# Two attention-and-MLP transformer blocks over eight 16×16 token images

A Trainium2 kernel in raw Bass, and a series of changes to it. Each change is traced through the code, then its result is given.

The kernel keeps all eight images of 256 tokens in `X` and runs two layers over them, each with an attention phase and an MLP phase that the semaphore `phase` separates. Every engine has its own instruction stream, and named semaphores per phase, counted up once or several times per image, order the streams against each other. In an MLP phase the vector engine computes the layer-norm statistics, gpsimd turns them into `rstd` in `inv_std`, the tensor engine transposes the tokens into PSUM bank 7, and `split_high` and `split_low` read that bank on the scalar and vector engines. `hidden` fills banks 0 to 3, the scalar engine applies Gelu, `down` fills bank 6, and the vector engine adds `XB`, which gpsimd prepared in `residual_bias`. In the last phase the sum goes to one of two buffers `Y[i % 2]`, and the sync engine stores it to `out` piece by piece.

## The inputs

The reference program's inputs, by name, type and shape:

~~~text
x: float32 [8, 16, 16, 192]
L0_conv_rope_2d: float32 [1, 16, 16, 16]
L0_conv_ln1_g: float32 [192]
L0_conv_ln1_b: float32 [192]
L0_conv_w_qkv: float32 [576, 192]
L0_conv_b_qkv: float32 [576]
L0_conv_w_proj: float32 [192, 192]
L0_conv_b_proj: float32 [192]
L0_conv_gamma_1: float32 [192]
L0_conv_ln2_g: float32 [192]
L0_conv_ln2_b: float32 [192]
L0_conv_w_fc1: float32 [768, 192]
L0_conv_b_fc1: float32 [768]
L0_conv_w_fc2: float32 [192, 768]
L0_conv_b_fc2: float32 [192]
L0_conv_gamma_2: float32 [192]
L1_conv_ln1_w: float32 [192]
L1_conv_ln1_b: float32 [192]
L1_conv_qkv_w: float32 [192, 576]
L1_conv_qkv_b: float32 [576]
L1_conv_proj_w: float32 [192, 192]
L1_conv_proj_b: float32 [192]
L1_conv_rel_pos_h: float32 [27, 16]
L1_conv_rel_pos_w: float32 [27, 16]
L1_conv_ln2_w: float32 [192]
L1_conv_ln2_b: float32 [192]
L1_conv_fc1_w: float32 [192, 768]
L1_conv_fc1_b: float32 [768]
L1_conv_fc2_w: float32 [768, 192]
L1_conv_fc2_b: float32 [192]
~~~

## The kernel

This version passes the check below. Parts that the changes do not touch are left out, as marked.

~~~python
from contextlib import ExitStack
from types import SimpleNamespace
import concourse.bass as bass
from concourse import mybir
ALU = mybir.AluOpType
ACT = mybir.ActivationFunctionType
AX = mybir.AxisListType.X
F32 = mybir.dt.float32
F32R = mybir.dt.float32r
I32 = mybir.dt.int32
B, H, W, C = 8, 16, 16, 192
NH, HD = 12, 16
WS = 14
NT = H * W
NM = WS * WS
NE = NT - NM
CH = NM // 2
NV = 4
NK = NT + NV
EK = NE + NV
ND = NM + 2 * EK
SB = NM + EK
F = 4 * C
MT = F // 128
PAIRS = NH // 2
NG = 2 * WS + 1
E0 = NM - 128
HP = 96
BIG = 1.0e30
EPS1 = (1e-6, 1e-5)
KSCALE = float(HD) ** -0.5
KQ_ACT, KQ_DVE = "act", "dve"
KQ_ENGINE = (
    {"k0": KQ_ACT, "k1": KQ_DVE, "k2": KQ_ACT, "q0": KQ_DVE, "q1": KQ_ACT, "q2": KQ_ACT},
    {"k0": KQ_ACT, "k1": KQ_DVE, "k2": KQ_ACT, "q0": KQ_DVE, "q1": KQ_ACT, "q2": KQ_ACT,
     "q3": KQ_DVE, "q4": KQ_ACT, "q5": KQ_ACT},
)
def build(nc, x, rope_cos, rope_sin, layers, consts, out):
    ctx = ExitStack()
    with ctx:
        def sb(name, shape, dt=F32):
            return ctx.enter_context(nc.sbuf_tensor(name, shape, dt))
        def sem(name):
            return ctx.enter_context(nc.semaphore(name))
        ps = ctx.enter_context(nc.psum_tensor("ps", [128, 8, 512], F32))
        S_BANK, ST_BANK, O_BANK, MISC = 0, 2, 4, 6
        X = sb("X", [128, 2 * B, C])
        XB = sb("XB", [128, 2, C])
# ... lines 49 to 54 left out
        XH = sb("XH", [128, 2, ND], F32R)
        XL = sb("XL", [128, ND], F32R)
        WQ = sb("WQ", [128, 4, 3 * C], F32R)
        WF = [sb(f"WF{l}", [128, 4, F], F32R) for l in range(2)]
        WP = [sb(f"WP{l}", [HP, 2, C]) for l in range(2)]
# ... lines 60 to 81 left out
        QK = sb("QK", [128, 2, 2 * C])
        QKab = sb("QKab", [128, 4, 2 * C])
        QKa, QKb = QKab[:, 0:2, :], QKab[:, 2:4, :]
        QS = sb("QS", [128, 2, NH, 128], F32R)
        QS0 = QS[:, :, 0:PAIRS, :].rearrange("p t m (s d) -> p t (m s) d", s=2)
        KS = sb("KS", [128, 2, NH, 64], F32R)
        QT = [sb(f"QT{p}", [128, NH, NT], F32R) for p in range(2)]
        KM = [sb(f"KM{p}", [128, NH, NK], F32R) for p in range(2)]
        V01 = [sb(f"V01{p}", [CH, 2, NH, 32]) for p in range(2)]
        VE = [sb(f"VE{p}", [128, PAIRS, 64]) for p in range(2)]
# ... lines 92 to 94 left out
        PT = PTb[0:CH, :].rearrange("p (s n) -> p s n", s=4)
        EL = sb("EL", [128, NH, EK])
        PE_ = sb("PE_", [128, NH, EK])
        PET = [sb(f"PET{p}", [128, PAIRS, NE]) for p in range(2)]
        OT = sb("OT", [128, 3, NT])
        rden = sb("rden", [128, 2, NH])
        ON = sb("ON", [128, 2, C])
        ONT = sb("ONT", [HP, 2, NT])
        rawf = raw[:].rearrange("p r n -> p (r n)")
        nG = 4 * NH * NG
        G = rawf[:, 0:nG].rearrange("p (a h j) -> p a h j", a=4, h=NH)
        QF = rawf[0:HP, nG:nG + 2 * NT].rearrange("p (f t) -> p f t", f=2)
        at = nG + 2 * NT
        DX = rawf[:, at:at + 2 * NH * WS].rearrange("p (a h j) -> p a h j", a=2, h=NH)
        at += 2 * NH * WS
        Mx = rawf[:, at:at + 4 * NH].rearrange("p (k a h) -> p k a h", k=2, a=2)
        SX = rawf[:, at + 4 * NH:at + 8 * NH].rearrange("p (k a h) -> p k a h", k=2, a=2)
        at += 8 * NH
        Mr = rawf[:, at:at + 3 * NH].rearrange("p (h r) -> p h r", r=3)
        Wr = rawf[:, at + 3 * NH:at + 6 * NH].rearrange("p (h r) -> p h r", r=3)
        KB = EL[0:4, :, :]
        GT = [PTb[:, 0:MT * NT].rearrange("p (m t) -> p m t", m=MT),
              QKab[:].rearrange("p a n -> p (a n)").rearrange("p (m t) -> p m t", m=MT)]
        Y = [OT[:].rearrange("p k t -> p (k t)")[:, 2 * C * p:2 * C * p + 2 * C].rearrange("p (t c) -> p t c", t=2)
             for p in range(2)]
        def events(prefix, names):
            return SimpleNamespace(**{n: sem(f"{prefix}_{n}") for n in names.split()})
        ATT = ("stats aggr veps rstd xn xT xh xl xd qkmm qk vmm v01 ve "
               "t1 t2 qkr hi lo kqT kq_act kq_dve "
               "smm mneg esub mTmm mT eexp eTmm pet "
               "stmm pexp av ave ot oTmm rden on onTmm ont proj xb x1")
        REL = "qfT qf gmm g sh rmax rsub rexp rsum rmul qrel ew"
        E = [events("a0", ATT), events("a1", ATT + " " + REL)]
        M = [events(f"m{l}", "stats aggr veps rstd xn xT xh xl f1 gelu f2 xb y") for l in range(2)]
        x_in, c_in = sem("x_in"), sem("c_in")
        store = [sem(f"store{p}") for p in range(2)]
        w_in = [sem(f"w_in{l}") for l in range(2)]
        ready_setup = sem("ready_setup")
        s_dve, s_pe = sem("s_dve"), sem("s_pe")
        phase = sem("phase")
        def prep_uses(l):
            rel = ["qf", "g0", "g1", "g2", "g3"] if l else []
            return ["x", "qk0", "qk1", "v01", "ve"] + rel + list(KQ_ENGINE[l])
        def turns(l):
            order = [(u, 0) for u in prep_uses(l)] + [(u, 0) for u in ("m", "e0", "e1")]
            for i in range(B):
# ... lines 141 to 143 left out
                if i + 1 < B:
                    order += [(u, i + 1) for u in ("m", "e0", "e1")]
            return order
        ORDER = [turns(l) for l in range(2)]
        TURN = [{u: n for n, u in enumerate(o)} for o in ORDER]
        def kq_count(l, u, i):
            mine = [n for n, e in KQ_ENGINE[l].items() if e == KQ_ENGINE[l][u]]
            return len(mine) * i + mine.index(u) + 1
        def misc_emptied(l, u, i):
            e = E[l]
            if u in KQ_ENGINE[l]:
                return (e.kq_act if KQ_ENGINE[l][u] == KQ_ACT else e.kq_dve), kq_count(l, u, i)
            if u[0] == "g":
                return e.g, 4 * i + int(u[1]) + 1
# ... lines 158 to 163 left out
        def misc(l, u, i):
            return ps[:, MISC + TURN[l][u, i] % 2, :]
        def wait_misc_free(pe, l, u, i):
            n = TURN[l][u, i]
            if n >= 2:
                s, v = misc_emptied(l, *ORDER[l][n - 2])
                pe.wait_ge(s, v)
        def evacuate(l, i, which, copy, eng, done):
            e, p = E[l], i % 2
            names = list(KQ_ENGINE[l])
            if i >= 2:
                eng.wait_ge(e.stmm, NH * (i - 1))
            for n, u in enumerate(names):
                if KQ_ENGINE[l][u] != which:
                    continue
                eng.wait_ge(e.kqT, len(names) * i + n + 1)
                bank = misc(l, u, i).rearrange("p (m t) -> p m t", m=2)
                j = int(u[1])
                if u[0] == "q":
                    copy(QT[p][:, 2 * j:2 * j + 2, :], bank).then_inc(done, 1)
                else:
                    odd = slice(64, 128) if l == 0 else slice(0, 64)
                    copy(KM[p][0:64, 4 * j:4 * j + 3:2, 0:NT], bank[0:64])
                    copy(KM[p][odd, 4 * j + 1:4 * j + 4:2, 0:NT], bank[64:128]).then_inc(done, 1)
        def heads(ap, n=NH):
            return ap.rearrange("p (h d) -> p h d", h=n)
        block = ctx.enter_context(nc.Block())
        PIECES = [
# ... lines 192 to 197 left out
        ]
        def piece_dram(t, b0, b1, rows, cols):
            return t[b0:b1, rows[0]:rows[1], cols[0]:cols[1], :].rearrange("b h w c -> h w b c")
        def piece_size(rows, cols):
            return (rows[1] - rows[0]) * (cols[1] - cols[0])
        @block.sync
        def _(sp):
            n_x = 0
            for b0 in range(B):
                for t, p0, rows, cols in PIECES:
                    n = piece_size(rows, cols)
                    sp.dma_start(X[p0:p0 + n, 2 * b0 + t, :], x[b0, rows[0]:rows[1], cols[0]:cols[1], :])\
                        .then_inc(x_in, 16)
                if b0 == 0:
                    for dst, src in ((ident[:], consts["ident"]), (padq[:], consts["padq"]),
                                     (padk[:], consts["padk"]), (cos_t[:], rope_cos), (sin_t[:], rope_sin),
                                     (vcon[:], consts["vcon"]), (kvirt[:], consts["kvirt"]),
                                     (hot[64:128, :], consts["hot"]), (shm[:], consts["shm"]),
                                     (Rbd[:], layers[1].rbd), (gam[:, 0, :], layers[0].gamma1),
                                     (gam[:, 1, :], layers[0].gamma2)):
                        sp.dma_start(dst, src).then_inc(c_in, 16)
            for i in range(B):
                sp.wait_ge(M[1].y, i + 1)
                for t, p0, rows, cols in PIECES:
                    n = piece_size(rows, cols)
                    sp.dma_start(out[i, rows[0]:rows[1], cols[0]:cols[1], :], Y[i % 2][p0:p0 + n, t, :])\
                        .then_inc(store[i % 2], 16)
            for p in range(2):
                sp.wait_ge(store[p], 16 * len(PIECES) * B // 2)
        N_CONST = 12 * 16
        def weight_loads(q, l):
            ly = layers[l]
            if l == 1:
                q.wait_ge(s_dve, setup_count("raw", 0))
                q.wait_ge(s_pe, 1)
            for dst, src in ((raw[:, 0, 0:3 * C], ly.wqkv[0:128, :]), (raw[0:64, 1, 0:3 * C], ly.wqkv[128:C, :]),
                             (raw[64:128, 1, 0:3 * C], ly.wqkv[128:C, :]),
                             (raw[:, 0, 3 * C:], ly.w1[0:128, :]), (raw[0:64, 1, 3 * C:], ly.w1[128:C, :]),
                             (raw[64:128, 1, 3 * C:], ly.w1[128:C, :]),
                             (lnp[:], ly.ln),
                             (WP[l][:], ly.wproj), (W2[l][:], ly.w2),
                             (b_qkv[l][:], ly.bqkv), (b_v0[l][:], ly.bqkv[:, C:]), (b_p[l][:], ly.bproj),
                             (b_2[l][:], ly.b2), (b_1[l][:], ly.b1)):
                q.dma_start(dst, src).then_inc(w_in[l], 16)
        N_W = 14 * 16
        SETUP_DVE = ["consts"] + [f"{n}{l}" for l in range(2) for n in ("lnbw", "raw", "bias")] + ["bare1"]
        def setup_count(name, l):
            return SETUP_DVE.index(name if l is None else f"{name}{l}") + 1
        @block.vector
        def _(dve):
            v = nc.vector
            def chain(ins, count=[0]):
                count[0] += 1
                ins.then_inc(ready_setup, 1)
                dve.wait_ge(ready_setup, count[0])
# ... lines 253 to 264 left out
            for p in range(2):
                chain(v.memset(V01[p][:, :, :, HD:HD + 1], 1.0))
            dve.wait_ge(c_in, N_CONST)
            for t in range(2):
                v.tensor_copy(QS0[:, t, :, 48:64], padq[:, t:t + 1, :].broadcast_to([128, NH, 16]))
# ... lines 270 to 276 left out
            def weights(l):
# ... lines 278 to 301 left out
                chain(v.tensor_scalar(b_v0[l][:, 0:C], b_v0[l][:, 0:C], KSCALE, None, ALU.mult))
                v.tensor_tensor(b_1[l][:], ps[:, 4, 2 * C:2 * C + MT], b_1[l][:], ALU.add).then_inc(s_dve, 1)
            def virtual_values(l):
                for p in range(2):
                    for k in range(2):
# ... lines 307 to 309 left out
                        chain(v.tensor_copy(VE[p][:, :, 32 * k + HD:32 * k + HD + 1],
                                      vcon[:, l, k, 1:2].unsqueeze(1).broadcast_to([128, PAIRS, 1])))
            def layer_norm(e, i, mlp):
                for t in range(2):
                    last = v.bn_stats(stats[:, t, :], X[:, 2 * i + t, :])
                last.then_inc(e.stats, 1)
                dve.wait_ge(e.stats, i + 1)
                if i >= 1:
                    dve.wait_ge(e.veps, i)
                for t in range(2):
                    last = v.bn_aggr(mv[:, t, :], stats[:, t, :])
                last.then_inc(e.aggr, 1)
                dve.wait_ge(e.rstd, i + 1)
                if i >= 1:
                    dve.wait_ge(e.xT, i)
                for t in range(2):
                    for dst, c0 in ((xn[:, t, 0:C], 0), (xn[:, t, C:C + 64], 128)):
                        last = v.tensor_scalar(dst, X[:, 2 * i + t, c0:C], mv[:, t, 0:1], rstd[:, t:t + 1],
                                               ALU.subtract, ALU.mult)
                last.then_inc(e.xn, 1)
            def split_low(e, i, bank):
                dve.wait_ge(e.xh, i + 1)
                v.tensor_tensor(XL[:, 0:NT], bank[:, 0:NT], XH[:, 0, 0:NT].bitcast(F32), ALU.subtract)
                v.tensor_tensor(XH[64:128, 1, 0:NT], bank[64:128, NT:2 * NT], XH[64:128, 1, 0:NT].bitcast(F32),
                                ALU.subtract).then_inc(e.xl, 1)
            def prep(l, i):
                e, p = E[l], i % 2
# ... lines 337 to 373 left out
                if l == 0:
                    dve.wait_ge(e.t1, i + 1)
                    dve.wait_ge(e.t2, 2 * i + 2)
                    v.tensor_tensor(QKa, QKa, QKb, ALU.add).then_inc(e.qkr, 1)
                    src, qs = QKa, QS0
                else:
                    src, qs = QK, QS
                    relative(i)
                dve.wait_ge(e.hi, i + 1)
                for t in range(2):
                    v.tensor_tensor(qs[:, t, :, 16:32], heads(src[:, t, 0:C]), qs[:, t, :, 0:16].bitcast(F32), ALU.subtract)
                    last = v.tensor_tensor(KS[:, t, :, 32:48], heads(src[:, t, C:]), KS[:, t, :, 0:16].bitcast(F32),
                                           ALU.subtract)
                    if l == 1:
                        last = v.tensor_tensor(
                            qs[:, t, :, 96:96 + 2 * WS].rearrange("p h (a j) -> p a h j", a=2),
                            G[:, 2 * t:2 * t + 2, :, 0:WS],
                            qs[:, t, :, 64:64 + 2 * WS].bitcast(F32).rearrange("p h (a j) -> p a h j", a=2), ALU.subtract)
                if l == 1:
                    last = v.tensor_tensor(qs[:, 1, :, 124:127], Mr, qs[:, 1, :, 92:95].bitcast(F32), ALU.subtract)
                last.then_inc(e.lo, 1)
                evacuate(l, i, KQ_DVE, v.tensor_copy, dve, e.kq_dve)
            def relative(i):
                e = E[1]
                n = 6 * i
                dve.wait_ge(e.g, 4 * i + 4)
                for k, (s, w) in enumerate(((8, 21), (4, 17), (2, 15), (1, WS))):
                    if k:
                        dve.wait_ge(e.sh, 4 * i + k)
                    v.copy_predicated(G[:, :, :, 0:w], shm[:, :, k:k + 1].unsqueeze(2).broadcast_to([128, 4, NH, w]),
                                      G[:, :, :, s:s + w]).then_inc(e.sh, 1)
                dve.wait_ge(e.sh, 4 * i + 4)
                T1 = G[:, 2:4, :, 0:WS]
                v.tensor_reduce(Mx[:, 0, :, :], T1[:, :, :, 0:2], AX, ALU.max)
                v.tensor_reduce(Mx[:, 1, :, :], T1[:, :, :, 2:WS], AX, ALU.max).then_inc(e.rmax, 1)
                dve.wait_ge(e.rmax, i + 1)
                for k, (a, b) in enumerate(((0, 2), (2, WS))):
                    last = v.tensor_tensor(DX[:, :, :, a:b], T1[:, :, :, a:b],
                                           Mx[:, k, :, :].unsqueeze(3).broadcast_to([128, 2, NH, b - a]), ALU.subtract)
                for r, (a, b) in enumerate(((1, 1), (0, 1), (1, 0))):
                    last = v.tensor_tensor(Mr[:, :, r], Mx[:, a, 0, :], Mx[:, b, 1, :], ALU.add)
                last.then_inc(e.rsub, 1)
                dve.wait_ge(e.rsub, i + 1)
                if i >= 1:
                    dve.wait_ge(e.kqT, len(KQ_ENGINE[1]) * i)
                v.tensor_copy(QS[:, 1, :, 92:95], Mr).then_inc(e.qrel, 1)
                dve.wait_ge(e.rexp, i + 1)
                v.tensor_reduce(SX[:, 0, :, :], DX[:, :, :, 0:2], AX, ALU.add)
                v.tensor_reduce(SX[:, 1, :, :], DX[:, :, :, 2:WS], AX, ALU.add).then_inc(e.rsum, 1)
                dve.wait_ge(e.rsum, i + 1)
                for r, (a, b) in enumerate(((1, 1), (0, 1), (1, 0))):
                    last = v.tensor_tensor(Wr[:, :, r], SX[:, a, 0, :], SX[:, b, 1, :], ALU.mult)
                last.then_inc(e.rmul, 1)
                dve.wait_ge(e.qrel, i + 1)
            def head_max(l, i, h):
                e = E[l]
                dve.wait_ge(e.smm, NH * i + h + 1)
                if i >= 1 and h == 0:
                    dve.wait_ge(e.mTmm, i)
                bank = ps[:, S_BANK + h % 2, :]
                v.tensor_reduce(mneg[:, 0, h:h + 1], bank[:, 0:NM], AX, ALU.max, negate=True)
                v.tensor_reduce(mneg[:, 1, h:h + 1], bank[:, NM:NM + SB], AX, ALU.max, negate=True)\
                    .then_inc(e.mneg, 1)
            def edge_sub(l, i, h):
                e = E[l]
                dve.wait_ge(e.mneg, NH * i + h + 1)
                if i >= 1 and h == 0:
                    dve.wait_ge(e.eexp, i)
                bank = ps[:, S_BANK + h % 2, :]
                v.tensor_scalar(EL[:, h, :], bank[:, 2 * NM:2 * NM + EK], mneg[:, 1, h:h + 1], None, ALU.add)\
                    .then_inc(e.esub, 1)
            def normalise(l, i, t):
# ... lines 446 to 452 left out
                v.tensor_tensor(heads(ON[:, t, :]), o[:, :, 0:HD],
                                rden[:, t, :].unsqueeze(2).broadcast_to([128, NH, HD]), ALU.mult).then_inc(e.on, 1)
            def residual(l, i):
                e = E[l]
                dve.wait_ge(e.proj, i + 1)
                dve.wait_ge(e.xb, i + 1)
                v.tensor_tensor(X[:, 2 * i:2 * i + 2, :], misc(l, "pr", i)[:, 0:2 * C].rearrange("p (t c) -> p t c", t=2),
                                XB[:], ALU.add).then_inc(e.x1, 1)
            def edge_weights(i):
                e = E[1]
                dve.wait_ge(e.eexp, i + 1)
                v.tensor_tensor(PE_[:, :, NE:NE + 3], PE_[:, :, NE:NE + 3], Wr, ALU.mult).then_inc(e.ew, 1)
            def attention(l):
                def scores(i, after):
                    for h in range(NH):
                        head_max(l, i, h)
                        if h:
                            edge_sub(l, i, h - 1)
                        if after is not None:
                            if h == 4:
                                normalise(l, after, 0)
                                normalise(l, after, 1)
                            if h == 9:
                                residual(l, after)
                    edge_sub(l, i, NH - 1)
                    if l:
                        edge_weights(i)
                layer_norm(E[l], 0, False)
                prep(l, 0)
                layer_norm(E[l], 1, False)
                scores(0, None)
                for i in range(B):
                    if i + 1 < B:
                        prep(l, i + 1)
                        if i + 2 < B:
                            layer_norm(E[l], i + 2, False)
                        scores(i + 1, i)
                    else:
                        normalise(l, i, 0)
                        normalise(l, i, 1)
                        residual(l, i)
            def mlp(l):
                m = M[l]
                layer_norm(m, 0, True)
                split_low(m, 0, ps[:, 7, :])
                layer_norm(m, 1, True)
                for i in range(B):
                    if i + 1 < B:
                        split_low(m, i + 1, ps[:, 7, :])
                    if i + 2 < B:
                        layer_norm(m, i + 2, True)
                    dve.wait_ge(m.f2, i + 1)
                    dve.wait_ge(m.xb, i + 1)
                    o = ps[:, 6, 0:2 * C].rearrange("p (t c) -> p t c", t=2)
                    if l == 0:
                        v.tensor_tensor(X[:, 2 * i:2 * i + 2, :], o, XB[:], ALU.add).then_inc(m.y, 1)
                    else:
                        if i >= 2:
                            dve.wait_ge(store[i % 2], 16 * len(PIECES) * (i // 2))
                        v.tensor_tensor(Y[i % 2], o, XB[:], ALU.add).then_inc(m.y, 1)
            def bare_keys():
                bk = heads(b_v0[1][0:4, 0:C])
                for k in range(2):
                    chain(v.tensor_copy(KB[:, :, 16 * k:16 * k + 16].bitcast(F32R), bk))
                v.tensor_tensor(KB[:, :, 32:48].bitcast(F32R), bk, KB[:, :, 0:16], ALU.subtract)
                v.tensor_copy(KB[:, :, 48:64], padk[0:4, 2:3, :].broadcast_to([4, NH, 16]))
                dve.drain().then_inc(s_dve, 1)
                for p in range(2):
                    v.tensor_copy(KM[p][64:128, :, :], hot[64:128, :].unsqueeze(1).broadcast_to([64, NH, NK]))
                dve.wait_ge(s_pe, 3)
                bank = ps[:, 5, 0:PAIRS * NV].rearrange("p (m k) -> p m k", m=PAIRS)
                for p in range(2):
                    v.tensor_copy(KM[p][0:64, 0:NH:2, NT:NK], bank[0:64])
                    v.tensor_copy(KM[p][0:64, 1:NH:2, NT:NK], bank[64:128])
            weights(0)
            virtual_values(0)
            dve.wait_ge(x_in, 16 * len(PIECES) * B)
            dve.drain().then_inc(phase, 1)
            for l in range(2):
# ... lines 532 to 548 left out
        def _(act):
            a = nc.scalar
            def copy(dst, src):
                return a.activation(dst, src, ACT.Copy)
            def split_high(e, i, bank, used, n):
                act.wait_ge(e.xT, i + 1)
                if i >= 1:
                    act.wait_ge(used, n * i)
                copy(XH[:, :, 0:NT], bank.rearrange("p (r t) -> p r t", r=2)).then_inc(e.xh, 1)
            def stack_high(l, i):
# ... lines 559 to 565 left out
                if i >= 1:
                    act.wait_ge(e.kqT, len(KQ_ENGINE[l]) * i)
                for t in range(2):
                    q = heads(src[:, t, 0:C]).unsqueeze(2).broadcast_to([128, NH, 2, HD])
                    k = heads(src[:, t, C:]).unsqueeze(2).broadcast_to([128, NH, 2, HD])
                    copy(qs[:, t, :, 0:64].rearrange("p h (s d) -> p h s d", s=2)[:, :, :, 0:HD], q)
                    last = copy(KS[:, t, :, 0:32].rearrange("p h (s d) -> p h s d", s=2), k)
                    if l == 1:
                        last = copy(qs[:, t, :, 64:64 + 2 * WS].rearrange("p h (a j) -> p a h j", a=2),
                                    G[:, 2 * t:2 * t + 2, :, 0:WS])
                last.then_inc(e.hi, 1)
# ... lines 577 to 584 left out
                for n in range(4):
                    act.wait_ge(e.gmm, 4 * i + n + 1)
                    t, f = n // 2, n % 2
                    copy(G[:, 2 * t:2 * t + 2, 6 * f:6 * f + 6, :],
                         misc(1, f"g{n}", i)[:, 0:12 * NG].rearrange("p (h a j) -> p a h j", h=6, a=2))\
                        .then_inc(e.g, 1)
            def relative_exp(i):
                e = E[1]
                act.wait_ge(e.rsub, i + 1)
                a.activation(DX, DX, ACT.Exp).then_inc(e.rexp, 1)
            def probabilities(l, i, h):
                e = E[l]
                n = NH * i + h
                act.wait_ge(e.stmm, n + 1)
                if n >= 4:
                    act.wait_ge(e.av, n - 3)
                a.activation(PT[:, h % 4, :], ps[0:CH, ST_BANK + h % 2, 0:2 * NM], ACT.Exp).then_inc(e.pexp, 1)
            def output(l, i, part):
                e = E[l]
# ... lines 604 to 606 left out
                if part == 0:
                    copy(OT[:, 0:2, :], ps[:, O_BANK, :].rearrange("p (k t) -> p k t", k=2)).then_inc(e.ot, 1)
                else:
                    copy(OT[:, 2, :], ps[:, O_BANK + 1, 0:NT]).then_inc(e.ot, 1)
            def output_T(l, i):
                e = E[l]
                act.wait_ge(e.onTmm, i + 1)
                if i >= 1:
                    act.wait_ge(e.proj, i)
                copy(ONT[:], misc(l, "on", i)[0:HP, :].rearrange("p (f t) -> p f t", f=2)).then_inc(e.ont, 1)
            def maxima_and_edges(l, i):
# ... lines 618 to 623 left out
                if i >= 1:
                    act.wait_ge(e.eTmm, 2 * i)
                a.activation(PE_[:], EL[:], ACT.Exp).then_inc(e.eexp, 1)
                for n, (m0, m1) in enumerate(((0, 4), (4, 6))):
                    act.wait_ge(e.eTmm, 2 * i + n + 1)
# ... lines 629 to 632 left out
            def attention(l):
                e = E[l]
                def prep(i):
                    split_high(e, i, misc(l, "x", i), e.vmm, 2)
                prep(0)
                if l:
                    relative_terms(0)
                    relative_exp(0)
                stack_high(l, 0)
                evacuate(l, 0, KQ_ACT, copy, act, e.kq_act)
                maxima_and_edges(l, 0)
                for i in range(B):
                    for h in range(NH):
                        probabilities(l, i, h)
                        if i + 1 < B:
                            if h == 1:
                                prep(i + 1)
                            if l and h == 5:
                                relative_terms(i + 1)
                            if l == 0 and h == 9:
                                stack_high(l, i + 1)
                        if h == 10:
                            output(l, i, 0)
                    if l and i + 1 < B:
                        stack_high(l, i + 1)
                        relative_exp(i + 1)
                    output(l, i, 1)
                    if i + 1 < B:
                        evacuate(l, i + 1, KQ_ACT, copy, act, e.kq_act)
                    output_T(l, i)
                    if i + 1 < B:
                        maxima_and_edges(l, i + 1)
            def mlp(l):
                m = M[l]
                split_high(m, 0, ps[:, 7, :], m.f1, 3)
                for i in range(B):
                    for k in range(MT):
                        n = 3 * i + k // 2
                        act.wait_ge(m.f1, n + 1)
                        if i >= 2 and k == 0:
                            act.wait_ge(m.f2, i - 1)
                        a.activation(GT[i % 2][:, k, :], ps[:, n % 4, NT * (k % 2):NT * (k % 2) + NT], ACT.Gelu,
                                     bias=b_1[l][:, k:k + 1]).then_inc(m.gelu, 1)
                    if i + 1 < B:
                        split_high(m, i + 1, ps[:, 7, :], m.f1, 3)
            act.drain().then_inc(phase, 1)
            for l in range(2):
# ... lines 680 to 683 left out
                if l == 0:
                    act.wait_ge(s_dve, setup_count("consts", None))
                mlp(l)
                if l == 0:
                    act.drain().then_inc(phase, 1)
        @block.gpsimd
        def _(pool):
            g = nc.gpsimd
            def inv_std(e, i, l):
                pool.wait_ge(e.aggr, i + 1)
                g.tensor_scalar(veps[:], mv[:, :, 1], EPS1[l], 1.0, ALU.add, ALU.mult).then_inc(e.veps, 1)
                pool.wait_ge(e.veps, i + 1)
                if i >= 1:
                    pool.wait_ge(e.xn, i)
                g.tensor_tensor(rstd[:], veps[:], nhalf[:], ALU.pow).then_inc(e.rstd, 1)
            def edge_copies(e, i):
                pool.wait_ge(e.xl, i + 1)
                for ap in (XH[:, 0, :], XH[:, 1, :], XL[:, :]):
                    g.tensor_scalar(ap[:, NK:NK + NE], ap[:, NM:NT].bitcast(F32), 1.0, 0.0, ALU.mult, ALU.add)\
                        .then_inc(e.xd, 1)
# ... lines 704 to 716 left out
            def residual_bias(e, i, bias, done):
                if i >= 1:
                    pool.wait_ge(done, i)
                for t in range(2):
                    last = g.tensor_tensor(XB[:, t, :], X[:, 2 * i + t, :], bias[:], ALU.add)
                last.then_inc(e.xb, 1)
            weight_loads(pool, 0)
            weight_loads(pool, 1)
            pool.wait_ge(s_dve, setup_count("bias", 0))
            pool.wait_ge(x_in, 16 * len(PIECES) * B)
            pool.drain().then_inc(phase, 1)
            for l in range(2):
                e, m = E[l], M[l]
                pool.wait_ge(phase, 4 * (2 * l + 1))
                inv_std(e, 0, l)
                edge_copies(e, 0)
                if l == 0:
                    sine_half(0)
                inv_std(e, 1, l)
                for i in range(B):
                    if i + 1 < B:
                        edge_copies(e, i + 1)
                    if l == 0 and i + 1 < B:
                        sine_half(i + 1)
                    if i + 2 < B:
                        inv_std(e, i + 2, l)
                    residual_bias(e, i, b_p[l], e.x1)
                pool.drain().then_inc(phase, 1)
                pool.wait_ge(phase, 4 * (2 * l + 2))
                inv_std(m, 0, l)
                inv_std(m, 1, l)
                for i in range(B):
                    if i + 2 < B:
                        inv_std(m, i + 2, l)
                    residual_bias(m, i, b_2[l], m.y)
                if l == 0:
                    pool.drain().then_inc(phase, 1)
        @block.tensor
        def _(pe):
            mm = nc.tensor.matmul
            T = nc.tensor.transpose
            def fold_biases(l):
                pe.wait_ge(s_dve, setup_count("lnbw", l))
                for w0, n, o in ((0, 2 * C, ps[:, 4, 0:2 * C]), (2 * C, C, ps[:, 5, 0:C])):
                    mm(o, lnb_w[:, 0, 0, :], raw[:, 0, w0:w0 + n], start=True, stop=False)
                    mm(o, lnb_w[0:64, 0, 1, :], raw[0:64, 1, w0:w0 + n], start=False, stop=True)
                for k in range(MT):
                    w0 = 3 * C + 128 * k
                    o = ps[:, 4, 2 * C + k:2 * C + k + 1]
                    mm(o, raw[:, 0, w0:w0 + 128], lnp[:, 0, 3:4], start=True, stop=False)
                    last = mm(o, raw[0:64, 1, w0:w0 + 128], lnp[0:64, 1, 3:4], start=False, stop=True)
                last.then_inc(s_pe, 1)
            def bare_keys():
                pe.wait_ge(s_dve, setup_count("bare1", None))
                for k in range(PAIRS):
                    last = T(ps[:, 5, NV * k:NV * k + NV], KB[:, 2 * k:2 * k + 2, :], ident[0:NV, 0:NV])
                last.then_inc(s_pe, 1)
            def transpose_tokens(e, i, bank):
                pe.wait_ge(e.xn, i + 1)
                for t in range(2):
                    T(bank[:, 128 * t:128 * t + 128], xn[:, t, 0:128], ident[:])
                    last = T(bank[:, NT + 128 * t:NT + 128 * t + 128],
                             xn[:, t, 128:C + 64], ident[:])
                last.then_inc(e.xT, 1)
# ... lines 781 to 786 left out
            def project_qk(l, i):
                e = E[l]
                pe.wait_ge(e.xl, i + 1)
                for t in range(2):
                    wait_misc_free(pe, l, f"qk{t}", i)
# ... lines 792 to 807 left out
            def relative_products(i):
# ... lines 809 to 818 left out
                for n in range(4):
                    wait_misc_free(pe, 1, f"g{n}", i)
                    t, f = n // 2, n % 2
                    mm(misc(1, f"g{n}", i)[:, 0:12 * NG], QF[:, f, 128 * t:128 * t + 128], Rbd[:],
                       start=True, stop=True).then_inc(e.gmm, 1)
            def transpose_stacks(l, i):
                e = E[l]
                pe.wait_ge(e.lo, i + 1)
                if l:
                    pe.wait_ge(e.qrel, i + 1)
                for u in KQ_ENGINE[l]:
                    wait_misc_free(pe, l, u, i)
# ... lines 831 to 841 left out
            def query(l, i, h):
                return QT[i % 2][:, h // 2 if l == 0 else h, :]
            def scores(l, i, h):
                e, p = E[l], i % 2
                n = NH * i + h
                if h == 0:
                    for u in (KQ_ACT, KQ_DVE):
                        k = list(KQ_ENGINE[l].values()).count(u)
                        pe.wait_ge(e.kq_act if u == KQ_ACT else e.kq_dve, k * (i + 1))
                if n >= 2:
                    pe.wait_ge(e.esub, n - 1)
                q = query(l, i, h)
                bank = ps[:, S_BANK + h % 2, :]
                mm(bank[:, 0:NM], q[:, 0:128], KM[p][:, h, 0:NM], start=True, stop=True)
                mm(bank[:, NM:NM + SB], q[:, 128:NT], KM[p][:, h, :], start=True, stop=True).then_inc(e.smm, 1)
            def transpose_maxima(l, i):
                e = E[l]
# ... lines 859 to 863 left out
            def transpose_edges(l, i):
                e = E[l]
                if l:
                    pe.wait_ge(e.ew, i + 1)
                else:
                    pe.wait_ge(e.eexp, i + 1)
# ... lines 870 to 936 left out
            def attention(l):
                e = E[l]
                def tokens(i):
                    wait_misc_free(pe, l, "x", i)
                    transpose_tokens(e, i, misc(l, "x", i))
                tokens(0)
                project_qk(l, 0)
                project_v(l, 0)
                if l:
                    relative_products(0)
                transpose_stacks(l, 0)
                for h in range(NH):
                    scores(l, 0, h)
                transpose_maxima(l, 0)
                transpose_edges(l, 0)
                for i in range(B):
                    more = i + 1 < B
                    for h in range(NH):
                        scores_T(l, i, h)
                        if h:
                            weighted_values(l, i, h - 1)
                        if more:
                            if h == 1:
                                tokens(i + 1)
                            if h == 3:
                                project_qk(l, i + 1)
                            if h == 5:
                                project_v(l, i + 1)
                            if l and h == 6:
                                relative_products(i + 1)
                    weighted_values(l, i, NH - 1)
                    if more:
                        transpose_stacks(l, i + 1)
                        for h in range(NH):
                            scores(l, i + 1, h)
                            if h == 2:
                                transpose_output(l, i)
                            if h == 6:
                                transpose_normalised(l, i)
                            if h == 9:
                                project_output(l, i)
                        transpose_maxima(l, i + 1)
                        transpose_edges(l, i + 1)
                    else:
                        transpose_output(l, i)
                        transpose_normalised(l, i)
                        project_output(l, i)
            def hidden(l, i):
                m = M[l]
                pe.wait_ge(m.xl, i + 1)
                for j in range(3):
                    n = 3 * i + j
                    if n >= 4:
                        pe.wait_ge(m.gelu, 2 * (n - 3))
                    for k in (2 * j, 2 * j + 1):
                        w = [WF[l][:, r, 128 * k:128 * k + 128] for r in range(4)]
                        last = split_product(ps[:, n % 4, NT * (k % 2):NT * (k % 2) + NT],
                                             (XH[:, 0, 0:NT], XL[:, 0:NT], XH[:, 1, 0:NT]), w, flip=True)
                    last.then_inc(m.f1, 1)
            def down(l, i):
                m = M[l]
                pe.wait_ge(m.gelu, MT * (i + 1))
                if i >= 1:
                    pe.wait_ge(m.y, i)
                for t in range(2):
                    for k in range(MT):
                        last = mm(ps[:, 6, C * t:C * t + C], GT[i % 2][:, k, 128 * t:128 * t + 128], W2[l][:, k, :],
                                  start=k == 0, stop=k == MT - 1)
                last.then_inc(m.f2, 1)
            def mlp(l):
                m = M[l]
                transpose_tokens(m, 0, ps[:, 7, :])
                for i in range(B):
                    hidden(l, i)
                    if i + 1 < B:
                        transpose_tokens(m, i + 1, ps[:, 7, :])
                    if i:
                        down(l, i - 1)
                down(l, B - 1)
            pe.wait_ge(w_in[0], N_W)
            pe.wait_ge(s_dve, setup_count("consts", None))
            fold_biases(0)
            pe.drain().then_inc(phase, 1)
            for l in range(2):
                pe.wait_ge(phase, 4 * (2 * l + 1))
# ... lines 1022 to 1030 left out
def tables():
    import numpy as np
    rows = np.array([n // WS for n in range(NM)] + [r for r in range(WS) for _ in range(W - WS)]
                    + [r for r in range(WS, H) for _ in range(W)])
# ... lines 1035 to 1040 left out
    def tiles(a):
        return np.ascontiguousarray(a.reshape(2, 128, *a.shape[1:]).swapaxes(0, 1))
# ... lines 1043 to 1079 left out
def kernel(**inputs):
# ... lines 1081 to 1086 left out
    def bc(v):
        return np.ascontiguousarray(np.broadcast_to(v, (128, v.shape[-1])))
    def by_tile(v):
        return np.ascontiguousarray(v.reshape(2, 128, -1).swapaxes(0, 1))
# ... lines 1091 to 1098 left out
    R = np.zeros((2, NG, HD), np.float32)
# ... lines 1100 to 1102 left out
    for h in range(6):
        rbd[h, :, h] = R.transpose(2, 0, 1)
    arrays["rbd"] = rbd.reshape(HP, 6 * 2 * NG)
    for l in range(2):
        g = (lambda n: a[f"L0_conv_{n}"]) if l == 0 else (lambda n: a[f"L1_conv_{n}"])
        if l == 0:
            wqkv, wproj, w1, w2 = g("w_qkv").T, g("w_proj").T, g("w_fc1").T, g("w_fc2").T
            ln = [g("ln1_g"), g("ln1_b"), g("ln2_g"), g("ln2_b")]
            bs = [g("b_qkv"), g("b_proj"), g("b_fc1"), g("b_fc2")]
        else:
            wqkv, wproj, w1, w2 = g("qkv_w"), g("proj_w"), g("fc1_w"), g("fc2_w")
            ln = [g("ln1_w"), g("ln1_b"), g("ln2_w"), g("ln2_b")]
            bs = [g("qkv_b"), g("proj_b"), g("fc1_b"), g("fc2_b")]
        arrays[f"wqkv{l}"] = wqkv
        arrays[f"w1{l}"] = w1
        arrays[f"wproj{l}"] = wproj.reshape(2, HP, C).swapaxes(0, 1)
        arrays[f"w2{l}"] = w2.reshape(MT, 128, C).swapaxes(0, 1)
        ln = np.stack(ln, 1)
        arrays[f"ln{l}"] = np.stack([ln[0:128], np.concatenate([ln[128:C], ln[128:C]])], 1)
        arrays[f"bqkv{l}"], arrays[f"bproj{l}"], arrays[f"b2{l}"] = bc(bs[0]), bc(bs[1]), bc(bs[3])
        arrays[f"b1{l}"] = bs[2].reshape(MT, 128).T
    nc = bacc.Bacc("TRN2", target_bir_lowering=False, num_devices=1)
    arrays = {f"in_{n}": np.ascontiguousarray(v) for n, v in arrays.items()}
    d = {n[3:]: nc.dram_tensor(n, v.shape, mybir.dt.from_np(v.dtype), kind="ExternalInput").ap()
         for n, v in arrays.items()}
    out = nc.dram_tensor("out_0", (B, H, W, C), F32, kind="ExternalOutput").ap()
    layers = [SimpleNamespace(**{n: d[f"{n}{l}"] for n in
                                 ("wqkv", "w1", "wproj", "w2", "ln", "bqkv", "bproj", "b2", "b1")})
              for l in range(2)]
    layers[0].gamma1, layers[0].gamma2, layers[1].rbd = d["gamma1"], d["gamma2"], d["rbd"]
    build(nc, d["x"], d["cos"], d["sin"], layers, {n: d[n] for n in tab}, out)
    r = run_bass_kernel_spmd(nc, [arrays], core_ids=[0])
    return r.results[0]["out_0"]
~~~

## The check

Each version is built for the chip and then run in the instruction-level simulator with its race detector on. The run must end, and the outputs must be finite and agree with the reference within bounds. A version can fail by a data race (a PSUM bank conflict among them), a semaphore race, a deadlock, NaN or inf, wrong values, a read of memory that it has not written, or a refusal by the build. The simulator fills memory that was never written with NaN and refuses most reads of bytes that still belong to an earlier tile.

## Change 1, to the kernel above

This one passes the check and is taken as given; a later change starts from it.

~~~diff
--- before.py
+++ after.py
@@ -390,7 +390,7 @@
                             G[:, 2 * t:2 * t + 2, :, 0:WS],
                             qs[:, t, :, 64:64 + 2 * WS].bitcast(F32).rearrange("p h (a j) -> p a h j", a=2), ALU.subtract)
                 if l == 1:
-                    last = v.tensor_tensor(qs[:, 1, :, 124:127], Mr, qs[:, 1, :, 92:95].bitcast(F32), ALU.subtract)
+                    last = v.tensor_tensor(qs[:, 1, :, 124:127], Mr[:], qs[:, 1, :, 92:95].bitcast(F32), ALU.subtract)
                 last.then_inc(e.lo, 1)
                 evacuate(l, i, KQ_DVE, v.tensor_copy, dve, e.kq_dve)
             def relative(i):
@@ -416,7 +416,7 @@
                 dve.wait_ge(e.rsub, i + 1)
                 if i >= 1:
                     dve.wait_ge(e.kqT, len(KQ_ENGINE[1]) * i)
-                v.tensor_copy(QS[:, 1, :, 92:95], Mr).then_inc(e.qrel, 1)
+                v.tensor_copy(QS[:, 1, :, 92:95], Mr[:]).then_inc(e.qrel, 1)
                 dve.wait_ge(e.rexp, i + 1)
                 v.tensor_reduce(SX[:, 0, :, :], DX[:, :, :, 0:2], AX, ALU.add)
                 v.tensor_reduce(SX[:, 1, :, :], DX[:, :, :, 2:WS], AX, ALU.add).then_inc(e.rsum, 1)
~~~

## Change 2, on top of change 1

~~~diff
--- before.py
+++ after.py
@@ -416,7 +416,7 @@
                 dve.wait_ge(e.rsub, i + 1)
                 if i >= 1:
                     dve.wait_ge(e.kqT, len(KQ_ENGINE[1]) * i)
-                v.tensor_copy(QS[:, 1, :, 92:95], Mr[:]).then_inc(e.qrel, 1)
+                v.tensor_copy(QS[:, 1, :, 92:95], Mr).then_inc(e.qrel, 1)
                 dve.wait_ge(e.rexp, i + 1)
                 v.tensor_reduce(SX[:, 0, :, :], DX[:, :, :, 0:2], AX, ALU.add)
                 v.tensor_reduce(SX[:, 1, :, :], DX[:, :, :, 2:WS], AX, ALU.add).then_inc(e.rsum, 1)
@@ -494,13 +494,10 @@
             def mlp(l):
                 m = M[l]
                 layer_norm(m, 0, True)
-                split_low(m, 0, ps[:, 7, :])
-                layer_norm(m, 1, True)
                 for i in range(B):
+                    split_low(m, i, ps[:, 7, :])
                     if i + 1 < B:
-                        split_low(m, i + 1, ps[:, 7, :])
-                    if i + 2 < B:
-                        layer_norm(m, i + 2, True)
+                        layer_norm(m, i + 1, True)
                     dve.wait_ge(m.f2, i + 1)
                     dve.wait_ge(m.xb, i + 1)
                     o = ps[:, 6, 0:2 * C].rearrange("p (t c) -> p t c", t=2)
~~~

The change restores plain `Mr` in the copy into `QS`, and in the vector engine's `mlp` runs `layer_norm` one image ahead instead of two, with `split_low(m, i, ...)` opening each iteration. Two things are to be checked: whether the waits on `m.aggr`, `m.rstd` and `m.xb` between `mlp` and the gpsimd loop can all be met in program order, and whether `Mr` and `Mr[:]` name the same elements.

In the vector engine's `mlp`, images 0 and 1 are normalised before trip 0 reaches `dve.wait_ge(m.f2, i + 1)` and `dve.wait_ge(m.xb, i + 1)`, so `m.aggr` stands at 2 there. Gpsimd serves `m.rstd` for both images, then opens its trip 0 with `inv_std(m, i + 2, l)`, which waits for `m.aggr` at 3. `residual_bias` for image 0 is behind it. The third increment belongs to vector trip 1, behind the wait on `m.xb`, so this circle is closed.

`Mr` is a view of `rawf` with dimensions (p, h, r), and `[:]` keeps all of them. Both spellings name the same elements.

The vector engine stops one line before `m.xb`, in a second circle. `m.f2` gets its first increment from `down(l, 0)`, which the tensor engine issues in its trip 1, after `hidden(l, 1)`. That call waits for `m.xl` at 2. Only `split_low` of image 1 supplies this, in vector trip 1, behind the unmet wait on `m.f2`. Layer 0's MLP phase never ends.

Verdict: it deadlocks.

Result: the version deadlocked.

~~~text
DeadlockException: Deadlock detected!
simulate(): machine quiescent with 47 timeline(s) still parked — deadlock:
  core 0 I-113: parked on SemWait { wait: SyncWait { sync_type: semaphore, id: 223, ant_name: Some("m1_y"), wait_mode: sem_ge_imm, wait_value: Some(1), wait_reg: None }, receive_overhead_ns: 0 }
  core 0 I-1350: parked on SemWait { wait: SyncWait { sync_type: semaphore, id: 208, ant_name: Some("m0_f2"), wait_mode: sem_ge_imm, wait_value: Some(1), wait_reg: None }, receive_overhead_ns: 11 }
  core 0 I-3419: parked on SemWait { wait: SyncWait { sync_type: semaphore, id: 206, ant_name: Some("m0_f1"), wait_mode: sem_ge_imm, wait_value: Some(4), wait_reg: None }, receive_overhead_ns: 8 }
[cut]
~~~

## Change 3, to the kernel above

~~~diff
--- before.py
+++ after.py
@@ -743,11 +743,13 @@
                     residual_bias(e, i, b_p[l], e.x1)
                 pool.drain().then_inc(phase, 1)
                 pool.wait_ge(phase, 4 * (2 * l + 2))
-                inv_std(m, 0, l)
-                inv_std(m, 1, l)
+                if l == 0:
+                    inv_std(m, 0, l)
+                else:
+                    inv_std(m, 0, l)
                 for i in range(B):
-                    if i + 2 < B:
-                        inv_std(m, i + 2, l)
+                    if i + 1 < B:
+                        inv_std(m, i + 1, l)
                     residual_bias(m, i, b_2[l], m.y)
                 if l == 0:
                     pool.drain().then_inc(phase, 1)
@@ -1009,6 +1011,8 @@
                 for i in range(B):
                     hidden(l, i)
                     if i + 1 < B:
+                        if i >= 0:
+                            pe.wait_ge(m.xl, i + 1)
                         transpose_tokens(m, i + 1, ps[:, 7, :])
                     if i:
                         down(l, i - 1)
~~~

The change makes gpsimd call `inv_std` one image ahead of `residual_bias` in the MLP phase instead of two, and adds a tensor-engine wait on `m.xl` before `transpose_tokens`. Two things are to be checked: whether `inv_std` and `residual_bias` can always meet the vector engine's waits on `m.rstd` and `m.xb` without a cycle, and whether `m.xl` can reach `i + 1` before the transposes of image `i + 1`.

Vector trip i issues `split_low` for image i + 1, `layer_norm` for image i + 2, waits for `m.f2` and `m.xb` at i + 1, and raises `m.y` to i + 1. Gpsimd issues `inv_std` 0, then in trip j `inv_std` j + 1 and `residual_bias` j, eight of each in all.

`layer_norm` of image i + 2 needs `m.rstd` at i + 3, from `inv_std` i + 2 in gpsimd trip i + 1. Before it stands `residual_bias` i, which waits for `m.y` at i, raised in vector trip i - 1, and itself raises `m.xb` to i + 1. `inv_std` i + 2 waits for `m.aggr` at i + 3, which the same `layer_norm` raises before its `m.rstd` wait, and for `m.xn` at i + 2 from the preceding one. Each of these gpsimd waits points to an earlier vector line, so no circle forms.

`hidden(l, i)` already opens with `pe.wait_ge(m.xl, i + 1)`, on the same engine and ahead of the added line. `split_low` of image i raises that count without needing the transposes of image i + 1, so the repeated wait is met on arrival.

Verdict: it passes the check.

Result: the version passed the check.

## Change 4, to the kernel above

~~~diff
--- before.py
+++ after.py
@@ -126,8 +126,7 @@
         REL = "qfT qf gmm g sh rmax rsub rexp rsum rmul qrel ew"
         E = [events("a0", ATT), events("a1", ATT + " " + REL)]
         M = [events(f"m{l}", "stats aggr veps rstd xn xT xh xl f1 gelu f2 xb y") for l in range(2)]
-        x_in, c_in = sem("x_in"), sem("c_in")
-        store = [sem(f"store{p}") for p in range(2)]
+        x_in, c_in, store = sem("x_in"), sem("c_in"), sem("store")
         w_in = [sem(f"w_in{l}") for l in range(2)]
         ready_setup = sem("ready_setup")
         s_dve, s_pe = sem("s_dve"), sem("s_pe")
@@ -221,9 +220,8 @@
                 for t, p0, rows, cols in PIECES:
                     n = piece_size(rows, cols)
                     sp.dma_start(out[i, rows[0]:rows[1], cols[0]:cols[1], :], Y[i % 2][p0:p0 + n, t, :])\
-                        .then_inc(store[i % 2], 16)
-            for p in range(2):
-                sp.wait_ge(store[p], 16 * len(PIECES) * B // 2)
+                        .then_inc(store, 16)
+            sp.wait_ge(store, 16 * len(PIECES) * B)
         N_CONST = 12 * 16
         def weight_loads(q, l):
             ly = layers[l]
@@ -508,7 +506,7 @@
                         v.tensor_tensor(X[:, 2 * i:2 * i + 2, :], o, XB[:], ALU.add).then_inc(m.y, 1)
                     else:
                         if i >= 2:
-                            dve.wait_ge(store[i % 2], 16 * len(PIECES) * (i // 2))
+                            dve.wait_ge(store, 16 * len(PIECES) * (i - 1))
                         v.tensor_tensor(Y[i % 2], o, XB[:], ALU.add).then_inc(m.y, 1)
             def bare_keys():
                 bk = heads(b_v0[1][0:4, 0:C])
~~~

The change replaces the two `store` semaphores, one per `Y` buffer, by a single `store` that counts every output DMA, and adapts both kinds of wait to it. Two things are to be checked: whether `store` reaching `16 * len(PIECES) * (i - 1)` implies that every DMA reading `Y[i % 2]` for image `i - 2` has finished, and whether the sync engine's last wait covers all output pieces.

Let n be `len(PIECES)`. The sync engine issues n DMAs per image, each adding 16 to `store`, and before image i it waits only for `M[1].y` at i + 1. Vector trips 0 and 1 fill `Y[0]` and `Y[1]` with no wait on `store`, since `i >= 2` is false, and raise `y` to 2. So 2n DMAs can be in flight when trip 2 waits for `16 * len(PIECES) * (i - 1)`, which is 16n, before it overwrites `Y[0]`.

Those DMAs can add 32n in any mix. With n - 1 of image 0's DMAs and one of image 1's complete, `store` has reached 16n while one DMA still reads `Y[0]`. The Trainium skill's page on DMA states that nothing orders DMAs across the 16 engines, and that a later DMA's completions can fill the count of a shared semaphore. The wait therefore does not identify image 0, which is a semaphore race on `store`.

The sync engine's last wait asks for 16n times 8, the sum of all increments, so it covers every piece. The vector wait in trip 2 still lets image 2 overwrite data that image 0's store is reading.

Verdict: it fails with a semaphore race.

Result: the version failed with a semaphore race.

~~~text
SemaphoreRace: DVE (I-2733) waits for semaphore $226 store >= 96, which can be met by SP (I-113) (incremented it to 16), SP (I-114) (incremented it to 32), SP (I-115) (incremented it to 48), SP (I-116) (incremented it to 64), SP (I-117) (incremented it to 80), SP (I-118) (incremented it to 96) and also by SP (I-120) (incremented it to 112), SP (I-121) (incremented it to 128), SP (I-122) (incremented it to 144), SP (I-123) (incremented it to 160), SP (I-124) (incremented it to 176), SP (I-125) (incremented it to 192): on hardware the wait may pass after either.
~~~

## Change 5, on top of change 3

~~~diff
--- before.py
+++ after.py
@@ -1011,8 +1011,6 @@
                 for i in range(B):
                     hidden(l, i)
                     if i + 1 < B:
-                        if i >= 0:
-                            pe.wait_ge(m.xl, i + 1)
                         transpose_tokens(m, i + 1, ps[:, 7, :])
                     if i:
                         down(l, i - 1)
~~~

The change removes the tensor engine's wait on `m.xl` that stood before `transpose_tokens(m, i + 1, ...)` in `mlp`, and leaves the gpsimd order as it was. Two things are to be checked: whether bank 7 is still read out by `split_low` for image `i` before the next transposes overwrite it, and whether the one-image-ahead `inv_std` order satisfies every wait on `m.rstd` and `m.xb`.

Bank 7 receives image i's transposes and has two readers. `split_high` copies it on the scalar engine and raises `m.xh`; `split_low` waits for `m.xh` at i + 1, reads the bank in two subtractions, and raises `m.xl` on the second. The Trainium skill's PSUM page calls the vector queue a strict FIFO and says that an increment attached to an engine instruction fires on completion. `hidden(l, i)` begins with `pe.wait_ge(m.xl, i + 1)` and precedes `transpose_tokens(m, i + 1, ps[:, 7, :])` on the tensor engine. Both readers are finished before the overwrite.

Gpsimd issues `inv_std` 0, 1, `residual_bias` 0, `inv_std` 2, `residual_bias` 1, and so on to `inv_std` 7 and both last biases. Take vector trip 1: `layer_norm` 3 raises `m.aggr` to 4 and waits for `m.rstd` at 4. `inv_std` 3 follows `residual_bias` 1, whose wait for `m.y` at 1 was met by vector trip 0. `m.xb` is then already 2, as trip 1 requires. Trip 0 is the same without a wait on `m.y`. Each later trip with a `layer_norm` shifts these counts by one, and trips 6 and 7 wait on gpsimd only through `m.xb`, so every wait is met.

Verdict: it passes the check.

Result: the version passed the check.
